# A change to a kernel

A Trainium2 kernel in raw Bass. Each change is traced through the code before it is run; then its result is given, and at the end why.

## The inputs

From the reference program:

~~~python
kernel_name = 'mk_conv_attn_hybrid_d2_conv_nhwc128_r2_4745e6'
~~~

The reference program's inputs, by name, type and shape:

~~~text
x: float32 [8, 32, 32, 64]
L0_conv_kernel: float32 [3, 3, 64, 64]
L0_conv_bias: float32 [64]
L0_conv_offset_w: float32 [3, 3, 64, 18]
L0_conv_offset_b: float32 [18]
L1_attn_Wq: float32 [64, 64]
L1_attn_bq: float32 [64]
L1_attn_Wk: float32 [64, 64]
L1_attn_bk: float32 [64]
L1_attn_Wv: float32 [64, 64]
L1_attn_bv: float32 [64]
L1_ffn_gate_w: float32 [32, 64]
L1_ffn_gate_b: float32 [32]
L1_ffn_weight1: float32 [32, 65, 256]
L1_ffn_weight2: float32 [32, 257, 64]
~~~

## The kernel

This version passes the check below. Parts that the changes do not touch are left out, as marked.

~~~python
from contextlib import ExitStack
import numpy as np
import concourse.bass as bass
from concourse import mybir
F32 = mybir.dt.float32
BF16 = mybir.dt.bfloat16
I32 = mybir.dt.int32
ALU = mybir.AluOpType
ACT = mybir.ActivationFunctionType
AX = mybir.AxisListType
B, H, W, C = 8, 32, 32, 64
T = H * W
P = 128
NT = T // P
BR = P // W
K = 3
NCH = NT + 1
HALO = 3
PR = 38
OCH = 2 * K * K
HB = 512
E, HID, TOP = 32, 256, 8
# ... lines 23 to 27 left out
NEG = -2.0 ** 43
ONE = 1
KINDS = 6
PW = BR * W
PIECES = T // PW
REACH = 5
# ... lines 34 to 49 left out
ACT_AT = dict(
# ... lines 51 to 54 left out
    rows=[-122, -118, -77, -72, -63, -59, -53, -48],
    half=[-50, 0],
# ... lines 57 to 87 left out
SP_AT = dict(
    second=[-160],
    tents=[-156],
# ... lines 91 to 94 left out
def constants():
    p = np.arange(P)
    r, w = p // W, p % W
    ident = np.eye(P)
    same = (p[:, None] // 2 == p[None, :] // 2) * 0.5
    diff = same * np.where(p[:, None] % 2 == 0, 1.0, -1.0)
    xbase = (w[:, None, None] + (np.arange(K) - 1)[None, :, None] - np.arange(W)[None, None, :]).reshape(P, -1)
    mask = np.where(p[None, :] > p[:, None], NEG, 0.0)
    half = np.full((P, NT), -0.5)
# ... lines 104 to 121 left out
def build(nc, dram, out):
    table, at = constants()
    x_blk = dram["x"].rearrange("b (t r) w c -> b (r w) t c", r=BR)
    near = nc.dram_tensor("near", (B, PIECES, K * K, KINDS * PW), F32, kind="Internal").ap()
    images = nc.dram_tensor("images", (B, C, T), F32, kind="Internal").ap()
    shifts = nc.dram_tensor("shifts", (B, P, 2 * P), F32, kind="Internal").ap()
    with ExitStack() as ctx:
        def sb(name, shape, dt=F32):
            return ctx.enter_context(nc.sbuf_tensor(name, shape, dt))
        def sem(name):
            return ctx.enter_context(nc.semaphore(name))
        const = sb("const", [P, table.shape[1]])
        def cst(name):
            return const[:, at[name][0]:at[name][1]]
# ... lines 136 to 140 left out
        s_past = sem("s_past")
        psum = ctx.enter_context(nc.psum_tensor("psum", [P, 8, HB], F32))
        ln2 = sb("ln2", [P, B, NT, C])
        logit_rows = sb("logits", [P, NG, T])
        logits = [logit_rows[:, g, :] for g in range(NG)]
        pm = sb("pm", [P, NG, T])
        with ExitStack() as conv:
# ... lines 148 to 151 left out
            img = csb("img", [P, 2, PR, W])
# ... lines 153 to 155 left out
            prep = Offsets(csb, csem, cst, psum, tok, img, flag, near, images, shifts, x_blk, s_past)
            convolve_and_attend(nc, dram, cst, const, at, psum, tok, x_blk, prep, near, images, shifts, img, flag, kern,
# ... lines 158 to 162 left out
        s_w = sem("s_w")
        lhs = sb("lhs", [C + 1, E, E])
        route(nc, dram, cst, psum, ln2, logits, pm, lhs, w1, w2, b2, pick, s_w, s_past)
        expert_out = sb("expert_out", [P, NG, GI, C])
        mlp(nc, cst, psum, w1, w2, b2, pick, s_w, lhs, expert_out)
        combine(nc, psum, tok, pm, expert_out, out)
class Offsets:
    def __init__(self, sb, sem, cst, psum, tok, img, flag, near, images, shifts, x_blk, s_past):
        self.cst, self.psum, self.tok, self.img, self.flag = cst, psum, tok, img, flag
        self.near, self.images, self.shifts, self.x_blk, self.s_past = near, images, shifts, x_blk, s_past
        self.ow_pair = sb("ow_pair", [P, K, 32])
        self.ow_last = sb("ow_last", [C, K, 32])
        self.ob = sb("ob", [P, 1])
        self.offT = sb("offT", [P, 2, P])
# ... lines 177 to 201 stand in the diff
        sync.wait_ge(self.s["off_sb"], b + 1)
        sync.dma_start(self.shifts[b].rearrange("p (h q) -> p h q", h=2), self.offT[:, :, :]).then_inc(self.s_shift[b % 2], 16)
# ... lines 204 to 213 stand in the diff
            ins = pe.transpose(self.psum[:, 0, q * P:(q + 1) * P],
                               self.tok[:, b, 2 * q:2 * q + 2, :].rearrange("p t c -> p (t c)"), self.cst("ident"))
        ins.then_inc(self.s["x_t"], 1)
    def keep_raw(self, eng, b, h):
        eng.wait_ge(self.s["x_t"], b + 1)
        if b >= 2:
# ... lines 220 to 231 stand in the diff
        dve.wait_ge(self.s["st"], 2 * b + 2)
# ... lines 233 to 268 stand in the diff
                pe.matmul(offP[32 * j:32 * j + 32, :].rearrange("m (h w) -> m h w", w=W)[:, :, a:z],
                          ow_pair[:, kx, :],
                          img[:, u, 8 * j + 2:8 * j + 10, a + kx - 1:z + kx - 1],
                          start=(n == 0), stop=False)
        for n, kx in enumerate((0, 2, 1)):
            a, z = max(0, 1 - kx), min(W, W + 1 - kx)
            for j in range(4):
                ins = pe.matmul(offP[32 * j:32 * j + 32, :].rearrange("m (h w) -> m h w", w=W)[:, :, a:z],
                                ow_last[:, kx, :],
                                img[0:C, u, 8 * j + 4:8 * j + 12, a + kx - 1:z + kx - 1],
                                start=False, stop=(n == K - 1))
        ins.then_inc(self.s["off_mm"], 1)
    def leave(self, act, b):
        act.wait_ge(self.s["off_mm"], b + 1)
        if b > 0:
            act.wait_ge(self.s["t_raw"], b)
            act.wait_ge(self.s_shift[(b - 1) % 2], 16 * ((b - 1) // 2 + 1))
            act.wait_ge(self.s["mx"], b)
        act.activation(self.offT[:, :, :], self.psum[:, 0, 0:2 * P].rearrange("p (h q) -> p h q", h=2), ACT.Identity,
                       bias=self.ob[:, 0:1]).then_inc(self.s["off_sb"], 1)
# ... lines 289 to 295 stand in the diff
                          kinds.unsqueeze(1).to_broadcast([P, 2, KINDS, PW]),
                          ALU.add).then_inc(self.s["t_raw"], 1)
        dve.tensor_reduce(self.mx[:, b:b + 1], self.offT[:, :, :], AX.XY, ALU.max,
                          apply_absolute_value=True).then_inc(self.s["mx"], 1)
    def tent(self, act, b, step):
        now = self.tents[:, :, PW:]
# ... lines 302 to 304 left out
        else:
            act.wait_ge(self.s["t_abs"], b + 1)
            act.activation(now, now, ACT.Relu, bias=1.0, scale=-1.0).then_inc(self.s["t_ok"], 1)
    def largest_of_all(self, dve):
        dve.wait_ge(self.s["mx"], B)
        dve.tensor_reduce(self.mx[:, B:B + 1], self.mx[:, 0:B], AX.X, ALU.max).then_inc(self.s["m1"], 1)
    def largest_in_row(self, pe):
        pe.wait_ge(self.s["m1"], 1)
        pe.transpose(self.psum[0:1, 0, 0:P], self.mx[:, B:B + 1], self.cst("ident")).then_inc(self.s["m2"], 1)
    def largest_shift(self, dve):
        dve.wait_ge(self.s["m2"], 1)
        dve.tensor_reduce(self.mrow[:, 0:1], self.psum[0:1, 0, 0:P].rearrange("p (j c) -> p j c", c=32)[:, :, 0:K * K],
                          AX.XY, ALU.max).then_inc(self.s["m3"], 1)
        dve.wait_ge(self.s["m3"], 1)
        dve.tensor_scalar(self.flag[:, :], self.mrow[:, 0:1], LIMIT, None, ALU.is_ge).then_inc(self.s["m4"], 1)
def convolve_and_attend(nc, dram, cst, const, at, psum, tok, x_blk, prep, near, images, shifts, img, flag, kern, kbias, wqk,
                        wv, bv, gate, ln2, logits, pm, s_past):
    ident, mask = cst("ident"), cst("mask")
    DEEP = 4
    XN = NT * K * K * W
    KX = K * W
    NG4 = B * PIECES
    STG, RING, ZRING = 3, 4, 3
    RROWS = RING * BR
    DIAG = (RROWS + 1) * W
    WN = K * REACH * RROWS * W
    with ExitStack() as ctx:
        def sb(name, shape, dt=F32):
            return ctx.enter_context(nc.sbuf_tensor(name, shape, dt))
        def sem(name):
            return ctx.enter_context(nc.semaphore(name))
        stage = sb("stage", [P, STG, K, KINDS, PW])
        wring = sb("wring", [P, WN + DIAG])
        zring = sb("zring", [P, ZRING, BR, K * C])
        conv_sb = sb("conv_sb", [P, HB])
        exact = sb("exact", [P, 2, 2, P], BF16)
        norm = Norm(sb, sem, cst, "an", s_past)
        norm2 = Norm(sb, sem, cst, "rn", s_past)
        ln = sb("ln", [P, 2, NT, C])
        channels = sb("channels", [P, T])
        lnT = channels[0:C + 1, :]
        rows4 = sb("rows4", [P, T // 4])
        qT = sb("qT", [P, T])
        kT = sb("kT", [P, T])
# ... lines 349 to 356 left out
        s = {n: sem("c_" + n) for n in names}
        s_const, s_rest, s_late = sem("s_const"), sem("s_rest"), sem("s_late")
        s_again = sem("c_again")
# ... lines 360 to 362 left out
        soon = (prep.ow_pair[:, :, :].rearrange("p a b -> p (a b)"), prep.ow_last[:, :, :].rearrange("p a b -> p (a b)"),
# ... lines 364 to 366 left out
        s_ones, s_exact = sem("c_ones"), sem("c_exact")
        f = {n: sem("f_" + n) for n in "both abs tx w_ok z_mm z_sb mm conv_ok xo".split()}
        s_stage = [sem(f"f_stage{n}") for n in range(STG)]
        flat_stage = stage.rearrange("p s k n q -> p (s k n q)")
        choice = Choice(sb, sem, "r0", logits[0], pm[:, 0, :], [flat_stage[:, n * T:(n + 1) * T] for n in range(3)])
# ... lines 372 to 418 left out
        def bank_free(pe, names, a, n, beside, lone=None):
# ... lines 420 to 423 left out
            if name == "turn":
                pe.wait_ge(prep.s["raw_lo"], b + 1)
                pe.wait_ge(prep.s["raw_hi"], b + 1)
            if name == "groups":
                pe.wait_ge(prep.s["gcp"], b + 1)
            if name == "offsets":
                pe.wait_ge(prep.s["off_sb"], b + 1)
            if name == "mix":
                pe.wait_ge(f["z_sb"], PIECES * b + i + 1)
            if name == "norm":
                pe.wait_ge(s["lnT"], ONE + b + 1)
# ... lines 435 to 447 left out
        def mix_piece(pe, m, bank, done):
            ks, cs = pieces[m]
            for n, c in enumerate(range(cs.start, cs.stop)):
                width = (ks.stop - ks.start) * K * C
                rhs = kp[:, 0:2, :] if ks.start == 0 else kp[:, 2, :]
                first = BR * c + ks.start
                ins = pe.matmul(psum[:, bank, n * width:(n + 1) * width],
                                img[:, 0, first:first + BR, :].rearrange("c r w -> c (r w)"), rhs,
                                start=True, stop=True)
            ins.then_inc(done, 1)
        def keep_piece(act, m, bank, done):
# ... lines 459 to 461 left out
            act.activation(mix[:, ks, cs, :], psum[:, bank, 0:n].rearrange("p (k c f) -> p k c f", **shape),
                           ACT.Copy).then_inc(done, 1)
# ... lines 464 to 469 left out
        def load_flag(eng):
            return eng.value_load(flag[0:1, 0:1], min_val=0, max_val=1)
        def image(a):
            return a if isinstance(a, int) else a - B
        def keep_logits(sync, a):
            g, r = divmod(a % B, GI)
            sync.wait_ge(s["lg_sb"], ONE + a + 1)
            for j in range(4):
                sync.dma_start(logits[g][E * r:E * r + E, j * (T // 4):(j + 1) * (T // 4)],
# ... lines 479 to 486 stand in the diff
                taps = near[b, p, K * kx:K * kx + K, :].rearrange("a n -> (a n)").unsqueeze(0)
                sync.dma_start(stage[W * kx:W * kx + W, q % STG].rearrange("p k n q -> p (k n q)"),
                               taps.to_broadcast([W, K * KINDS * PW])).then_inc(s_stage[q % STG], 16)
        def normed(a):
# ... lines 491 to 493 left out
        def pool_prepare(pool, b, n):
            if n in POOL_AT["normalise"]:
                prep.normalise(pool, b)
        def pool_attention(pool, a, n):
            if n in POOL_AT["centre"]:
                norm.centre(pool, tok[:, image(a)], a, s["ln"])
            if n in POOL_AT["norm"]:
# ... lines 501 to 503 left out
                pool.tensor_tensor(tok[:, image(a)], tok[:, image(a)], bv[:, :].unsqueeze(1).to_broadcast([P, NT, C]),
# ... lines 505 to 512 left out
        def column_tents(act, q, step):
            dx = stage[0:KX, q % STG, :, 0, :]
            if step == 0:
                act.wait_ge(s_stage[q % STG], K * 16 * (q // STG + 1))
                act.activation(dx, dx, ACT.Abs, bias=cst("negx")[0:KX, 0:1]).then_inc(f["abs"], 1)
            else:
                act.wait_ge(f["abs"], q + 1)
                act.activation(dx, dx, ACT.Relu, bias=1.0, scale=-1.0).then_inc(f["tx"], 1)
        def keep_rows(act, q):
# ... lines 522 to 524 left out
            act.activation(zring[0:KX, q % ZRING].rearrange("p (s e) f -> p e s f", e=2),
                           psum[0:KX, 0:2, 0:2 * K * C].rearrange("p e (s f) -> p e s f", s=2),
                           ACT.Copy).then_inc(f["z_sb"], 1)
        def conv_leave(act, b, half):
            act.wait_ge(f["mm"], 2 * PIECES * b + (10 if half == 0 else 2 * PIECES))
            if b > 0:
                act.wait_ge(f["xo"], b)
            rows = slice(C * half, C * half + C)
            act.activation(conv_sb[rows, :], psum[rows, 2 + half, :], ACT.Identity,
                           bias=kbias[rows, 0:1]).then_inc(f["conv_ok"], 1)
        def conv_sum(dve, b, half):
            rows, others = slice(C * half, C * half + C), slice(C - C * half, P - C * half)
            dve.wait_ge(f["conv_ok"], 2 * b + half + 1)
            dve.tensor_tensor(conv_sb[rows, :], psum[others, 2 + half, :], conv_sb[rows, :], ALU.add).then_inc(f["both"], 1)
        def act_leave(act, a, n):
# ... lines 540 to 543 left out
            act.activation(pT[:, t % DEEP, j * P:(j + nb) * P], psum[:, prob_bank(n, a), 0:nb * P],
                           ACT.Copy).then_inc(s["pe"], 1)
        def keep_channels(act, done):
            blocks = lnT[0:C, :].rearrange("c (q h p) -> c q h p", h=2, p=P)
            for h in range(2):
                ins = act.activation(blocks[:, :, h, :], psum[C * h:C * h + C, 4, :].rearrange("c (q p) -> c q p", p=P),
                                     ACT.Copy)
            ins.then_inc(done, 1)
        def act_prepare(act, b, n):
            if n in ACT_AT["raw"]:
                prep.keep_raw(act, b, 0)
            if n in ACT_AT["leave"]:
                prep.leave(act, b)
            if n in ACT_AT["tent"]:
                prep.tent(act, b, ACT_AT["tent"].index(n))
        def act_convolve(act, b, n):
# ... lines 560 to 563 left out
            if n in ACT_AT["rows"]:
                keep_rows(act, PIECES * b + ACT_AT["rows"].index(n))
            if n in ACT_AT["half"]:
                conv_leave(act, b, ACT_AT["half"].index(n))
        def act_attention(act, a, n):
            if n in ACT_AT["norm"]:
                act.wait_ge(s["xt"], ONE + a + 1)
                act.wait_ge(s["qk"], ONE + a)
                keep_channels(act, s["lnT"])
            if n in ACT_AT["query"]:
                act.wait_ge(s["qk"], ONE + a + 1)
                for h in range(2):
                    act.activation(qT[C * h:C * h + C, :], wide(0, a)[0:C, :], ACT.Copy, scale=scale).then_inc(s["q_sb"], 1)
            if n in ACT_AT["prob"]:
                act_leave(act, a, ACT_AT["prob"].index(n))
            if n in ACT_AT["exp"]:
                t = ACT_AT["exp"].index(n)
                act.wait_ge(s["mx"], ONE + a * NT + t + 1)
# ... lines 582 to 585 left out
                act.activation(prob[:, t % 2, 0:(t + 1) * P].rearrange("p (h k) -> p h k", k=row_half(t)),
                               score_rows(t, a), ACT.Exp,
                               bias=negmax[:, t:t + 1], accum_out=rsum[:, 0, t:t + 1]).then_inc(s["ex"], 1)
# ... lines 589 to 591 left out
            if n in ACT_AT["logits"]:
                act.wait_ge(s["lg"], ONE + a + 1)
                act.wait_ge(s["lg_ok"], ONE + 64 * a)
                act.activation(rows4[:, :], psum[:, 4, 0:T // 4], ACT.Copy).then_inc(s["lg_sb"], 1)
            if n in ACT_AT["out"]:
                act.wait_ge(s["pv"], ONE + (a + 1) * (NT // 2))
                act.wait_ge(s["ot"], ONE + a)
                act.activation(oT[:, :], psum[:, 7, :], ACT.Copy).then_inc(s["oT"], 1)
        def dve_prepare(dve, b, n):
            if n in DVE_AT["raw"]:
                prep.keep_raw(dve, b, 1)
            if n in DVE_AT["statistics"]:
# ... lines 604 to 609 stand in the diff
                    prep.largest_of_all(dve)
        def dve_convolve(dve, b, n):
            if n in DVE_AT["weights"]:
                g, ky = divmod(DVE_AT["weights"].index(n), K)
                weights(dve, PIECES * b + g, ky)
            if n in DVE_AT["sum"]:
                conv_sum(dve, b, DVE_AT["sum"].index(n))
            if n in DVE_AT["tokens"]:
                dve.wait_ge(f["xo"], b + 1)
                add_halves(dve, b, s["x1"])
                if b == B - 1:
                    prep.largest_shift(dve)
        def dve_attention(dve, a, n):
# ... lines 623 to 638 left out
            if n in DVE_AT["max"]:
                t = DVE_AT["max"].index(n)
                dve.wait_ge(s["sc"], ONE + 2 * (a * NT + t + 1))
                dve.tensor_reduce(negmax[:, t:t + 1], score_rows(t, a), AX.XY, ALU.max,
                                  negate=True).then_inc(s["mx"], 1)
# ... lines 644 to 646 left out
            if n in DVE_AT["weigh"]:
                dve.wait_ge(s["ot"], ONE + a + 1)
                dve.wait_ge(s["rs"], ONE + a + 1)
                for h in range(2):
                    dve.tensor_tensor(att[:, h::2, :], psum[:, 7 - h, 0:NT // 2 * C].rearrange("p (t f) -> p t f", f=C),
                                      rsum[:, 1, h::2].unsqueeze(2).to_broadcast([P, NT // 2, C]),
                                      ALU.mult).then_inc(s["at"], 1)
# ... lines 654 to 669 left out
        def weights(dve, q, ky):
            rows = wring[0:KX, 0:WN].rearrange("p (k d r) -> p k d r", k=K, d=REACH)
            place = slice(q % RING * PW, (q % RING + 1) * PW)
# ... lines 673 to 676 left out
            dve.tensor_tensor(rows[:, ky, :, place], stage[0:KX, q % STG, ky, 1:, :],
                              stage[0:KX, q % STG, ky, 0, :].unsqueeze(1).to_broadcast([KX, REACH, PW]),
                              ALU.mult).then_inc(f["w_ok"], 1)
        def pe_score(pe, a, t):
# ... lines 681 to 686 stand in the diff
            parts = 2 if t > 2 else 1
            n = half // parts
            for c in range(parts):
                for h in ((1,) if t == 0 else (1, 0)):
                    bank = score_bank(t, a) + (0 if t == 0 else h)
                    first = (0 if t == 0 else h * half) + c * n
# ... lines 693 to 696 left out
            for h in range(2):
                ins = pe.matmul(psum[:, score_bank(t, a) + (0 if t == 0 else 1), half - P:half], exact[C:P, h, 0, :],
                                exact[C:P, h, 1, :], start=False, stop=(h == 1))
            ins.then_inc(s["sc"], 1 if t > 0 else 2)
        def pe_turn_prob(pe, a, n):
            t, j, nb = chunks[n]
            pe.wait_ge(s["ex"], ONE + a * NT + t + 1)
            for m in range(nb):
                ins = pe.transpose(psum[:, prob_bank(n, a), m * P:(m + 1) * P],
                                   prob[:, t % 2, (j + m) * P:(j + m + 1) * P], ident)
# ... lines 707 to 718 left out
        def to_channels(pe, src, done):
            for q in range(NT // 2):
                ins = pe.transpose(psum[:, 4, q * P:(q + 1) * P],
                                   src[:, 2 * q:2 * q + 2, :].rearrange("p t c -> p (t c)"), ident)
            ins.then_inc(done, 1)
        def pe_prepare(pe, b, n):
            if n in PE_AT["turn"]:
                bank_free(pe, in_z, b, n, True)
                prep.to_channels(pe, b)
            if n in PE_AT["groups"]:
                bank_free(pe, in_z, b, n, True)
                prep.group_sums(pe, b)
            if n in PE_AT["offsets"]:
                bank_free(pe, in_z, b, n, True)
                if b == 0:
                    pe.wait_ge(s_rest, 16 * (1 + len(soon)))
                    pe.wait_ge(s_late, 16 * len(late))
                prep.offsets(pe, b)
        def pe_convolve(pe, b, n, touched):
# ... lines 738 to 740 left out
            if n in PE_AT["pair"]:
                i = PE_AT["pair"].index(n)
                conv_pair(pe, b, i, touched)
                if b == B - 1 and i == 2 * PIECES - 1:
                    pe.wait_ge(f["z_sb"], NG4)
                    prep.largest_in_row(pe)
            if n in PE_AT["back"]:
                conv_back(pe, b)
        def pe_attention(pe, a, n, beside=True):
            if n in PE_AT["norm"]:
                pe.wait_ge(s["ln"], ONE + a + 1)
                bank_free(pe, in_s, a, n, beside)
                pe.sem_inc(s_past, 1)
# ... lines 754 to 759 stand in the diff
                                    start=True, stop=True)
                ins.then_inc(s["qk"], 1)
            if n in PE_AT["score"]:
                t = PE_AT["score"].index(n)
# ... lines 764 to 778 left out
            if n in PE_AT["gate"]:
                pe.wait_ge(s["lnT2"], ONE + a + 1)
                bank_free(pe, in_s, a, n, beside)
                for j in range(4):
                    ins = pe.matmul(psum[E * j:E * j + E, 4, 0:T // 4], gate[:, :], lnT[:, j * (T // 4):(j + 1) * (T // 4)],
# ... lines 784 to 794 left out
        def mix_rows(pe, q):
            b, g = divmod(q, PIECES)
            for n in range(2):
                for kx in range(K):
                    for e in range(2):
                        row = HALO - e + BR * g + 2 * n + e
                        ins = pe.matmul(psum[W * kx:W * kx + W, e, n * K * C:(n + 1) * K * C],
                                        img[C * e:C * e + C, b % 2, row, :], kern[C * e:C * e + C, kx, :],
                                        start=True, stop=True)
            ins.then_inc(f["z_mm"], 1)
        def row_products(i, touched):
            found = []
            for ky in range(K):
                for half in range(2):
                    for e in range(2):
                        y = 2 * i + e
                        first = y - ky - 1
                        lo, hi = max(first, 16 * half), min(first + REACH, 16 * half + 16)
# ... lines 813 to 844 left out
        def fast_path_over(eng):
            eng.wait_ge(s["lg_ok"], ONE + 64 * B)
            eng.wait_ge(s["ln2"], ONE + B)
            eng.wait_ge(choice.s_tk, 1)
        def sync_again(sync):
# ... lines 850 to 854 left out
            for b in range(B):
                sync.wait_ge(s["g_x1"], ONE + b)
                sync.dma_start(prep.rows(0), images[b].rearrange("c (h w) -> c h w", w=W)).then_inc(s["g_img"], 16)
                sync.dma_start(img[C:P, 0, HALO - 1:HALO - 1 + H, :],
                               images[b].rearrange("c (h w) -> c h w", w=W)).then_inc(s["g_img"], 16)
                sync.dma_start(prep.offT[:, :, :], shifts[b].rearrange("p (h q) -> p h q", h=2)).then_inc(s["g_img"], 16)
# ... lines 861 to 876 left out
        def act_again(act):
            fast_path_over(act)
            with act.Fori(0, B) as b:
# ... lines 880 to 882 left out
                act.activation(slow_x, slow_x, ACT.Relu, bias=1.0, scale=-1.0).then_inc(s["g_tent"], 1)
# ... lines 884 to 888 left out
                with act.Fori(0, NT // 2) as jt:
                    for h in range(2):
# ... lines 891 to 894 left out
                        act.activation(gy, gy, ACT.Relu, bias=1.0, scale=-1.0).then_inc(s["g_y"], 1)
                        for k in range(K):
                            for c in range(NCH):
# ... lines 898 to 900 left out
                                act.activation(gT[:, c, :, :].rearrange("p x q -> p (x q)"),
                                               psum[:, 0, 0:K * P], ACT.Copy).then_inc(s["g_ev"], 1)
                        act.wait_ge(s["g_mm"], ONE + (bt + 1) * K)
                        act.activation(conv_sb[C * h:C * h + C, bass.ds(jt * P, P)], psum[0:C, 2, 0:P],
                                       ACT.Identity, bias=kbias[0:C, 0:1]).then_inc(s["g_conv"], 1)
# ... lines 906 to 909 left out
        def dve_again(dve):
            fast_path_over(dve)
            dve.wait_ge(s_again, 16 * (B + 1))
            with dve.Fori(0, B) as b:
# ... lines 914 to 921 left out
                with dve.Fori(0, NT) as t:
# ... lines 923 to 930 left out
                    for k in range(K):
                        for c in range(NCH):
                            dve.wait_ge(s["g_tp"], ONE + bt * K * NCH + (k * NCH + c))
                            dve.tensor_tensor(
# ... lines 935 to 937 left out
                                .to_broadcast([P, K, BR, W]), ALU.mult).then_inc(s["g_w"], 1)
# ... lines 939 to 948 left out
        def pe_again(pe):
            fast_path_over(pe)
            with pe.Fori(0, B) as b:
# ... lines 952 to 982 left out
                for q in range(4):
                    ins = pe.transpose(psum[:, 3, q * P:(q + 1) * P], conv_sb[:, q * P:(q + 1) * P], ident)
# ... lines 985 to 989 left out
        def unless_near(eng, again):
            eng.wait_ge(prep.s["m4"], 1)
            large = load_flag(eng)
            with eng.If(large < 1):
                eng.nop()
            with eng.Else():
                again(eng)
        touched = [set() for _ in range(B)]
        with nc.Block() as block:
            @block.sync
            def _(sync):
                for b in range(2):
                    prep.load(sync, b)
                for name, dst in zip(late_names, late):
                    sync.dma_start(dst, dram[name]).then_inc(s_late, 16)
                for b in range(2, B):
                    prep.load(sync, b)
                for x in starts[0::3]:
                    sync.sem_inc(x, ONE)
                for turn in turns(SP_AT):
                    for n in range(STEPS):
                        for b, at in images_at(SP_AT, turn, n):
                            if at in SP_AT["second"]:
                                prep.second_half(sync, b)
                            if at in SP_AT["tents"]:
                                prep.keep_tents(sync, b)
# ... lines 1016 to 1019 left out
                for n in range(2):
                    sync.wait_ge(prep.s_img[n], 16 * (B // 2))
                    sync.wait_ge(prep.s_shift[n], 16 * (B // 2))
                sync.wait_ge(s["lg_ok"], ONE + 64 * B)
                unless_near(sync, sync_again)
            @block.gpsimd
# ... lines 1026 to 1035 stand in the diff
                        for b, at in images_at(POOL_AT, turn, n):
                            pool_prepare(pool, b, at)
                            pool_attention(pool, b, at)
                unless_near(pool, pool_again)
            @block.scalar
            def _(act):
                act.dma_start(const[:, 0:early], dram["const"][:, 0:early]).then_inc(s_const, 16)
                act.dma_start(const[:, early:], dram["const"][:, early:]).then_inc(s_rest, 16)
# ... lines 1044 to 1049 stand in the diff
                            act_prepare(act, b, at)
                            act_convolve(act, b, at)
                            act_attention(act, b, at)
                            if b == B - 1 and at == ACT_CHOICE:
                                choice.exponentials(act)
                unless_near(act, act_again)
            @block.vector
            def _(dve):
# ... lines 1058 to 1067 stand in the diff
                            dve_prepare(dve, b, at)
                            dve_convolve(dve, b, at)
                            dve_attention(dve, b, at)
                            if b == B - 1 and at in DVE_CHOICE:
                                dve_choice(dve, DVE_CHOICE.index(at))
                unless_near(dve, dve_again)
# ... lines 1074 to 1081 stand in the diff
                            pe_prepare(pe, b, at)
                            pe_convolve(pe, b, at, touched[b])
                            pe_attention(pe, b, at)
                unless_near(pe, pe_again)
class Norm:
    def __init__(self, sb, sem, cst, tag, s_past):
        self.tmp = sb(tag + "_tmp", [P, 2, NT, C])
        self.small = sb(tag + "_small", [P, 3, NT])
        self.half = cst("half")
        self.s_past = s_past
        (self.s_sum, self.s_mean, self.s_xc, self.s_sq, self.s_var, self.s_eps,
         self.s_rstd) = (sem(f"{tag}_{n}") for n in ("sum", "mean", "xc", "sq", "var", "eps", "rstd"))
    def sums(self, dve, src, b):
        small = self.small
        dve.tensor_reduce(small[:, 0, :], src, AX.X, ALU.add).then_inc(self.s_sum, 1)
        dve.wait_ge(self.s_sum, b + 1)
        dve.tensor_scalar(small[:, 0, :], small[:, 0, :], -1.0 / C, None, ALU.mult).then_inc(self.s_mean, 1)
# ... lines 1099 to 1102 left out
    def centre(self, pool, src, b, done):
# ... lines 1104 to 1107 left out
        pool.tensor_tensor(xc, src, small[:, 0, :].unsqueeze(2).to_broadcast([P, NT, C]), ALU.add).then_inc(self.s_xc, 1)
        pool.wait_ge(self.s_xc, b + 1)
        pool.tensor_tensor(sq, xc, xc, ALU.mult).then_inc(self.s_sq, 1)
    def finish(self, pool, dst, b, done, free, uses):
# ... lines 1112 to 1114 left out
        pool.tensor_scalar(small[:, 2, :], small[:, 1, :], 1.0 / C, LN_EPS, ALU.mult, ALU.add).then_inc(self.s_eps, 1)
        pool.wait_ge(self.s_eps, b + 1)
        pool.tensor_tensor(small[:, 2, :], small[:, 2, :], self.half, ALU.pow).then_inc(self.s_rstd, 1)
        pool.wait_ge(self.s_rstd, b + 1)
        pool.wait_ge(free, uses)
        pool.tensor_tensor(dst, xc, small[:, 2, :].unsqueeze(2).to_broadcast([P, NT, C]), ALU.mult).then_inc(done, 1)
class Choice:
    def __init__(self, sb, sem, tag, logits, pm, work):
# ... lines 1123 to 1126 left out
        (self.s_mx, self.s_ex, self.s_rc, self.s_pr, self.s_top, self.s_rep,
         self.s_tk) = (sem(f"{tag}_{n}") for n in ("mx", "ex", "rc", "pr", "top", "rep", "tk"))
    def largest(self, dve):
        dve.tensor_reduce(self.nmx[:, :], self.logits, AX.X, ALU.max, negate=True).then_inc(self.s_mx, 1)
    def exponentials(self, act, run=0):
        act.wait_ge(self.s_mx, run + 1)
        act.activation(self.ex, self.logits, ACT.Exp, bias=self.nmx[:, 0:1],
                       accum_out=self.tsum[:, 0:1]).then_inc(self.s_ex, 1)
    def probabilities(self, dve, run=0):
# ... lines 1136 to 1138 left out
        dve.tensor_scalar(self.pr, self.ex, self.tsum[:, 1:2], None, ALU.mult).then_inc(self.s_pr, 1)
# ... lines 1140 to 1145 left out
    def keep(self, dve, run=0):
        dve.wait_ge(self.s_rep, run + 1)
        dve.scalar_tensor_tensor(self.pm, self.left, 0.0, self.pr, ALU.is_lt, ALU.mult).then_inc(self.s_tk, 1)
def route(nc, dram, cst, psum, ln2, logits, pm, lhs, w1, w2, b2, pick, s_w, s_past):
    ident = cst("ident")
    with ExitStack() as ctx:
        def sb(name, shape, dt=F32):
            return ctx.enter_context(nc.sbuf_tensor(name, shape, dt))
        def sem(name):
            return ctx.enter_context(nc.semaphore(name))
        work = sb("work", [P, 3, T])
        choice = Choice(sb, sem, "r1", logits[1], pm[:, 1, :], [work[:, n, :] for n in range(3)])
        takenT = sb("takenT", [P, NG, NT, P])
        s = {n: sem("r_" + n) for n in "pad tt tT po pT".split()}
        with nc.Block() as block:
# ... lines 1161 to 1181 left out
            def _(act):
                choice.exponentials(act)
                act.wait_ge(s["pad"], 2)
                for g in range(NG):
                    act.wait_ge(s["tt"], g + 1)
                    act.activation(takenT[:, g].rearrange("p a q -> p (a q)"),
                                   psum[:, 2 * g:2 * g + 2, :].rearrange("p a q -> p (a q)"),
                                   ACT.Copy).then_inc(s["tT"], 1)
                    act.wait_ge(s["po"], g + 1)
                    for h in range(2):
                        act.activation(lhs[0:C, :, g * GI + h:(g + 1) * GI:2].rearrange("c e q -> c q e"),
                                       psum[C * h:C * h + C, 4 + g, 0:GI // 2 * E]
                                       .rearrange("c (q e) -> c q e", e=E), ACT.Copy).then_inc(s["pT"], 1)
# ... lines 1195 to 1213 left out
def mlp(nc, cst, psum, w1, w2, b2, pick, s_w, lhs, expert_out):
    ident = cst("ident")
    QN = P // E
    NI = E // QN
    with ExitStack() as ctx:
        def sb(name, shape, dt=F32):
            return ctx.enter_context(nc.sbuf_tensor(name, shape, dt))
        def sem(name):
            return ctx.enter_context(nc.semaphore(name))
# ... lines 1223 to 1225 left out
        s = {n: sem("e_" + n) for n in "h gelu t hT o out moved zero kept".split()}
        layer1 = psum[:, 0:4, :].rearrange("p a q -> p (a q)").rearrange("p (i q) -> p i q", i=NI)
        with nc.Block() as block:
# ... lines 1229 to 1267 left out
            def _(dve):
# ... lines 1269 to 1277 left out
                for u in range(GI):
                    rows = slice(E * u, E * u + E)
                    dve.tensor_copy(expert_out[rows, :, u, :],
                                    psum[rows, 1, 0:NG * C].rearrange("p (g f) -> p g f", g=NG)).then_inc(s["kept"], 1)
# ... lines 1282 to 1285 left out
def combine(nc, psum, tok, pm, expert_out, out):
    pieces = [(g, h) for g in range(NG) for h in range(NT // 2)]
    out_tok = out.rearrange("b (t r) w c -> (r w) b t c", r=BR)
    with ExitStack() as ctx:
        def sem(name):
            return ctx.enter_context(nc.semaphore(name))
        s = {n: sem("f_" + n) for n in "y x st_sync st_act".split()}
        def store(eng, odd, done):
            for n, (g, h) in enumerate(pieces):
                images, t = slice(g * GI, (g + 1) * GI), 2 * h + odd
                eng.wait_ge(s["x"], n + 1)
                eng.dma_start(out_tok[:, images, t, :], tok[:, images, t, :]).then_inc(done, 16)
            eng.wait_ge(done, 16 * len(pieces))
# ... lines 1299 to 1324 left out
    for k, half in ((0, 0), (1, C), (2, 0)):
# ... lines 1326 to 1370 left out
~~~

## The check

Each version is built for the chip and then run in the instruction-level simulator with its race detector on. The run must end, and the outputs must be finite and agree with the reference within bounds. A version can fail by a data race, a semaphore race, a deadlock, NaN or inf, wrong values, a read of memory that it has not written, or a refusal by the build. The simulator fills memory that was never written with NaN and refuses most reads of bytes that still belong to an earlier tile.

## Change 1, to the kernel above

~~~diff
--- before.py
+++ after.py
@@ -177,25 +177,28 @@
         self.tents = sb("tents", [P, 2, KINDS * PW])
         self.st = sb("st", [C, 2, 6])
         self.mv = sb("mv", [C, 2])
-        self.gs = sb("gs", [C, 8])
+        self.gs = sb("gs", [P, 8])
         self.mx = sb("mx", [P, B + 1])
         self.mrow = sb("mrow", [1, 2])
         self.s_x = [sem(f"s_x{n}") for n in range(3)]
         self.s_up = [sem(f"s_up{n}") for n in range(2)]
         self.s_img = [sem(f"s_img{n}") for n in range(2)]
         self.s_shift = [sem(f"s_shift{n}") for n in range(2)]
-        self.s_near = sem("s_near")
+        self.s_near = [sem(f"s_near{n}") for n in range(4)]
         self.s = {n: sem("p_" + n) for n in ("pad0 x_t raw_lo raw_hi st mv grp gcp vv rs1 rstd nmr pn off_mm off_sb t_raw t_abs "
-                                             "t_ok mx m1 m2 m3 m4").split()}
+                                             "t_ok mx m1 m2 m3 m4 twin up0").split()}
     def rows(self, b):
         return self.img[0:C, b % 2, HALO:HALO + H, :]
-    def half_rows(self, b, h):
-        return self.rows(b).rearrange("c (q h r) w -> c q h (r w)", h=2, r=BR)[:, :, h, :]
+    def twin(self, b):
+        return self.img[C:P, b % 2, HALO - 1:HALO - 1 + H, :]
+    def half_rows(self, rows, h):
+        return rows.rearrange("c (q h r) w -> c q h (r w)", h=2, r=BR)[:, :, h, :]
     def load(self, sync, b):
         sync.dma_start(self.tok[:, b, :, :], self.x_blk[b]).then_inc(self.s_x[min(b, 2)], 16)
     def second_half(self, sync, b):
         sync.wait_ge(self.s["pn"], b + 1)
-        sync.dma_start(self.img[C:P, b % 2, HALO - 1:HALO - 1 + H, :], self.rows(b)).then_inc(self.s_up[b % 2], 16)
+        if b > 0:
+            sync.dma_start(self.twin(b), self.rows(b)).then_inc(self.s_up[b % 2], 16)
         sync.dma_start(self.images[b].rearrange("c (h w) -> c h w", w=W), self.rows(b)).then_inc(self.s_img[b % 2], 16)
     def keep_tents(self, sync, b):
         to = self.near[b]
@@ -204,10 +207,10 @@
         sync.wait_ge(self.s["t_ok"], b + 1)
         for j in range(4):
             place = to[2 * j:2 * j + 2].rearrange("h a n -> a h n")
-            sync.dma_start(place[:, :, PW:], self.tents[32 * j:32 * j + K * K, :, PW:]).then_inc(self.s_near, 16)
-            sync.dma_start(place[:, :, 0:PW], self.tents[32 * j + K * K:32 * j + OCH, :, 0:PW]).then_inc(self.s_near, 16)
-    def tents_kept(self, eng, b):
-        eng.wait_ge(self.s_near, 16 * 8 * (b + 1))
+            sync.dma_start(place[:, :, PW:], self.tents[32 * j:32 * j + K * K, :, PW:]).then_inc(self.s_near[j], 16)
+            sync.dma_start(place[:, :, 0:PW], self.tents[32 * j + K * K:32 * j + OCH, :, 0:PW]).then_inc(self.s_near[j], 16)
+    def tents_kept(self, eng, b, j):
+        eng.wait_ge(self.s_near[j], 16 * 2 * (b + 1))
     def to_channels(self, pe, b):
         pe.wait_ge(self.s_x[min(b, 2)], 16 if b < 2 else 16 * (B - 2))
         for q in range(NT // 2):
@@ -220,12 +223,22 @@
             eng.wait_ge(self.s_img[b % 2], 16 * (b // 2))
         src = self.psum[C * h:C * h + C, 0, :].rearrange("c (q n) -> c q n", n=P)
         if h == 0:
-            eng.activation(self.half_rows(b, h), src, ACT.Copy).then_inc(self.s["raw_lo"], 1)
+            ins = eng.activation(self.half_rows(self.rows(b), h), src, ACT.Copy)
         else:
-            eng.tensor_copy(self.half_rows(b, h), src).then_inc(self.s["raw_hi"], 1)
+            ins = eng.tensor_copy(self.half_rows(self.rows(b), h), src)
+        if b == 0:
+            ins.then_inc(self.s["twin"], 1)
+            if h == 0:
+                ins = eng.activation(self.half_rows(self.twin(b), h), src, ACT.Copy)
+            else:
+                ins = eng.tensor_copy(self.half_rows(self.twin(b), h), src)
+        ins.then_inc(self.s["raw_lo" if h == 0 else "raw_hi"], 1)
     def statistics(self, dve, b):
-        dve.wait_ge(self.s["raw_lo"], b + 1)
-        dve.wait_ge(self.s["raw_hi"], b + 1)
+        if b == 0:
+            dve.wait_ge(self.s["twin"], 2)
+        else:
+            dve.wait_ge(self.s["raw_lo"], b + 1)
+            dve.wait_ge(self.s["raw_hi"], b + 1)
         for n in range(2):
             dve.bn_stats(self.st[:, n, :], self.rows(b)[:, 16 * n:16 * n + 16, :].rearrange("c h w -> c (h w)")
                          ).then_inc(self.s["st"], 1)
@@ -233,36 +246,52 @@
         if b > 0:
             dve.wait_ge(self.s["grp"], b)
         dve.bn_aggr(self.mv[:, :], self.st[:, :, :]).then_inc(self.s["mv"], 1)
-    def group_place(self, b):
-        return self.psum[0:C, 0, 0:3]
+    def group_rows(self, b):
+        return slice(0, P if b == 0 else C)
     def group_sums(self, pe, b):
-        grp = self.group_place(b)
         pe.wait_ge(self.s["mv"], b + 1)
-        pe.matmul(grp[:, 0:2], self.cst("same")[0:C, 0:C], self.mv[:, :], start=True, stop=True)
-        pe.matmul(grp[:, 2:3], self.cst("diff")[0:C, 0:C], self.mv[:, 0:1], start=True, stop=True).then_inc(self.s["grp"], 1)
+        for c in range(0, self.group_rows(b).stop, C):
+            grp = self.psum[c:c + C, 0, 0:3]
+            pe.matmul(grp[:, 0:2], self.cst("same")[0:C, 0:C], self.mv[:, :], start=True, stop=True)
+            ins = pe.matmul(grp[:, 2:3], self.cst("diff")[0:C, 0:C], self.mv[:, 0:1], start=True, stop=True)
+        ins.then_inc(self.s["grp"], 1)
     def scales(self, dve, b):
-        gs = self.gs
+        gs = self.gs[self.group_rows(b), :]
         dve.wait_ge(self.s["grp"], b + 1)
         if b > 0:
             dve.wait_ge(self.s["pn"], b)
-        dve.tensor_copy(gs[:, 0:3], self.group_place(b)).then_inc(self.s["gcp"], 1)
+        dve.tensor_copy(gs[:, 0:3], self.psum[self.group_rows(b), 0, 0:3]).then_inc(self.s["gcp"], 1)
         dve.wait_ge(self.s["gcp"], b + 1)
         dve.scalar_tensor_tensor(gs[:, 3:4], gs[:, 2:3], gs[:, 2:3], gs[:, 1:2],
                                  ALU.mult, ALU.add).then_inc(self.s["vv"], 1)
     def normalise(self, pool, b):
-        gs = self.gs
+        gs = self.gs[self.group_rows(b), :]
         pool.wait_ge(self.s["vv"], b + 1)
         pool.sem_inc(self.s_past, 1)
         pool.tensor_scalar(gs[:, 3:4], gs[:, 3:4], GN_EPS, None, ALU.add).then_inc(self.s["rs1"], 1)
         pool.wait_ge(self.s["rs1"], b + 1)
-        pool.tensor_tensor(gs[:, 4:5], gs[:, 3:4], self.cst("half")[0:C, 0:1], ALU.pow).then_inc(self.s["rstd"], 1)
-        pool.wait_ge(self.s["rstd"], b + 1)
-        pool.tensor_scalar(self.rows(b), self.rows(b), gs[:, 0:1], gs[:, 4:5], ALU.subtract, ALU.mult).then_inc(self.s["pn"], 1)
+        pool.tensor_tensor(gs[:, 4:5], gs[:, 3:4], self.cst("half")[self.group_rows(b), 0:1], ALU.pow).then_inc(self.s["rstd"], 1)
+        if b > 0:
+            pool.wait_ge(self.s["rstd"], b + 1)
+            pool.tensor_scalar(self.rows(b), self.rows(b), gs[:, 0:1], gs[:, 4:5],
+                               ALU.subtract, ALU.mult).then_inc(self.s["pn"], 1)
+    def normalise_first(self, dve):
+        gs = self.gs
+        dve.wait_ge(self.s["raw_lo"], 1)
+        dve.wait_ge(self.s["raw_hi"], 1)
+        dve.wait_ge(self.s["rstd"], 1)
+        dve.tensor_scalar(self.rows(0), self.rows(0), gs[0:C, 0:1], gs[0:C, 4:5],
+                          ALU.subtract, ALU.mult).then_inc(self.s["pn"], 1)
+        dve.tensor_scalar(self.twin(0), self.twin(0), gs[C:P, 0:1], gs[C:P, 4:5],
+                          ALU.subtract, ALU.mult).then_inc(self.s["up0"], 1)
     def offsets(self, pe, b):
         img, ow_pair, ow_last = self.img, self.ow_pair, self.ow_last
         u, offP = b % 2, self.psum[:, 0, 0:2 * P]
         pe.wait_ge(self.s["pn"], b + 1)
-        pe.wait_ge(self.s_up[u], 16 * (b // 2 + 1))
+        if b == 0:
+            pe.wait_ge(self.s["up0"], 1)
+        else:
+            pe.wait_ge(self.s_up[u], 16 * (b // 2 + u))
         for n, kx in enumerate((1, 0, 2)):
             a, z = max(0, 1 - kx), min(W, W + 1 - kx)
             for j in range(4):
@@ -289,7 +318,8 @@
     def distances(self, dve, b):
         kinds = self.cst("kinds").rearrange("p (k n) -> p k n", k=KINDS)
         if b > 0:
-            self.tents_kept(dve, b - 1)
+            for j in range(4):
+                self.tents_kept(dve, b - 1, j)
         dve.wait_ge(self.s["off_sb"], b + 1)
         dve.tensor_tensor(self.tents[:, :, :].rearrange("p h (k n) -> p h k n", k=KINDS),
                           self.offT[:, :, :].unsqueeze(2).to_broadcast([P, 2, KINDS, PW]),
@@ -479,8 +509,8 @@
                                rows4[E * j:E * j + E, :]).then_inc(s["lg_ok"], 16)
         def load_piece(sync, q):
             b, p = divmod(q, PIECES)
-            if p == 0:
-                prep.tents_kept(sync, b)
+            if p % 2 == 0:
+                prep.tents_kept(sync, b, p // 2)
             if q >= STG:
                 sync.wait_ge(f["w_ok"], K * (q - STG + 1))
             for kx in range(K):
@@ -604,6 +634,12 @@
                 prep.statistics(dve, b)
             if n in DVE_AT["scales"]:
                 prep.scales(dve, b)
+                if b == 0:
+                    dve.wait_ge(s_rest, 16 * (1 + len(soon)))
+                    for h in range(2):
+                        dve.tensor_copy(exact[C:P, h, 0, :], ident[C * h:C * h + C, :]).then_inc(s_exact, 1)
+                        dve.tensor_copy(exact[C:P, h, 1, :], mask[C * h:C * h + C, :]).then_inc(s_exact, 1)
+                    prep.normalise_first(dve)
             if n in DVE_AT["distances"]:
                 prep.distances(dve, b)
                 if b == B - 1:
@@ -681,6 +717,7 @@
             if t == 0:
                 pe.wait_ge(s["q_sb"], ONE + 2 * (a + 1))
                 pe.wait_ge(s["k_sb"], ONE + 2 * (a + 1))
+                pe.wait_ge(s_exact, 4)
             if t == 1 and alone(a):
                 pe.wait_ge(prep.s["m3"], 1)
             half = row_half(t)
@@ -754,6 +791,7 @@
                 to_channels(pe, normed(a), s["xt"])
             if n in PE_AT["project"]:
                 pe.wait_ge(s["lnT"], ONE + a + 1)
+                pe.wait_ge(s_ones, 1)
                 bank_free(pe, in_s, a, n, beside)
                 for h in range(2):
                     ins = pe.matmul(psum[:, 4 + h, :], wqk[:, :], lnT[:, h * HB:(h + 1) * HB],
@@ -1026,10 +1064,8 @@
             def _(pool):
                 pool.memset(img[:, :, :, :], 0.0).then_inc(prep.s["pad0"], 1)
                 pool.wait_ge(prep.s["pad0"], 1)
-                pool.memset(lnT[C:C + 1, :], 1.0).then_inc(s_ones, 1)
                 for x in starts[1::3]:
                     pool.sem_inc(x, ONE)
-                pool.wait_ge(s_ones, 1)
                 pool.wait_ge(s_const, 16)
                 for turn in turns(POOL_AT):
                     for n in range(STEPS):
@@ -1044,6 +1080,9 @@
                 for name, dst in zip(soon_names, soon):
                     act.dma_start(dst, dram[name]).then_inc(s_rest, 16)
                 act.wait_ge(prep.s["pad0"], 1)
+                act.activation(lnT[C:C + 1, :], img[C:C + 1, 0, 0, 0:1].to_broadcast([1, T]), ACT.Identity,
+                               bias=1.0).then_inc(s_ones, 1)
+                act.wait_ge(s_ones, 1)
                 for turn in turns(ACT_AT):
                     for n in range(STEPS):
                         for b, at in images_at(ACT_AT, turn, n):
@@ -1058,10 +1097,6 @@
                 for x in starts[2::3]:
                     dve.sem_inc(x, ONE)
                 dve.wait_ge(prep.s["pad0"], 1)
-                dve.wait_ge(s_rest, 16 * (1 + len(soon)))
-                for h in range(2):
-                    dve.tensor_copy(exact[C:P, h, 0, :], ident[C * h:C * h + C, :]).then_inc(s_exact, 1)
-                    dve.tensor_copy(exact[C:P, h, 1, :], mask[C * h:C * h + C, :]).then_inc(s_exact, 1)
                 for turn in turns(DVE_AT):
                     for n in range(STEPS):
                         for b, at in images_at(DVE_AT, turn, n):
@@ -1074,8 +1109,6 @@
             @block.tensor
             def _(pe):
                 pe.wait_ge(s_const, 16)
-                pe.wait_ge(s_exact, 4)
-                pe.wait_ge(s_ones, 1)
                 for turn in turns(PE_AT):
                     for n in range(STEPS):
                         for b, at in images_at(PE_AT, turn, n):
~~~

### Trace

1. Hunks in order.
 - `gs` grows to [P, 8]. `s_near` becomes four semaphores. `twin` and `up0` are added. `half_rows` takes its rows. `second_half` skips the twin DMA for b=0.
 - `keep_tents`/`tents_kept` go per j.
 - `keep_raw(0)` also writes `twin(0)` from PSUM bank 0. `statistics(0)` waits on `twin`.
 - `group_sums(0)` also writes bank 0, partitions 64:128. `scales(0)`/`normalise(0)` use 128 rows. `normalise_first` moves to VectorE.
 - `offsets` waits `up0` or a shifted `s_up` count.
 - `distances` and `load_piece` wait per j.
 - The `exact` copies move into the scales step of b=0, and their PE wait moves to `pe_score` t==0. The `s_ones` wait moves to "project".
 - The ones row of `lnT` moves from a Pool memset to a ScalarE activation. The start-up waits go.

2. Do the four near semaphores count right? Each image adds 2*16 to each j; the wait is `16 * 2 * (b + 1)`: 32 at b=0, 128 at b=3, 256 at b=7. `place = to[2 * j:2 * j + 2]` holds pieces 2j and 2j+1, and `load_piece` waits at p=0,2,4,6 for j=0..3, so piece 5 is covered by j=2 at p=4. Could image b+1 raise a count early? `keep_tents(b+1)` needs `t_ok` of b+1, which needs `distances(b+1)`, which waits for all four of b. DVE also waits for all four before it rewrites `tents`. Closed.

3. Upper half counts. `s_up[0]` rises for b=2,4,6; `16 * (b // 2 + u)` gives 16, 32, 48. `s_up[1]` rises for b=1,3,5,7; the formula gives 16, 32, 48, 64. The counts agree. `s_img` still rises for every image, so `sync.wait_ge(prep.s_img[n], 16 * (B // 2))` is met.

4. Image 0 copies. ACT reads psum[0:64, 0] twice and writes every other block of four rows in img[0:64] rows 3..34 and in img[64:128] rows 2..33; DVE does the same from psum[64:128] for the other blocks. The two engines are in different quadrants of bank 0, so no collision follows by the Trainium skill's PSUM page. Both engines waited `pad0`, so the memset is ordered before. `twin` gets one increment from each engine and is waited at its total of 2; `rows(0)` is complete then. Is the second copy's end known? `normalise_first` waits `raw_lo` and `raw_hi` at 1, and each is attached to a twin write. The first copies are covered by the `twin` wait already made on DVE.

5. Does `group_sums(0)` overwrite bank 0 while a second copy reads it? `mv` now implies only `twin`, not `raw_lo`. DVE's second read precedes `bn_aggr` on its FIFO queue. For ACT, `bank_free(pe, in_z, b, n, True)` runs before "groups", and its "turn" branch waits `raw_lo` and `raw_hi` at b+1. The selection lines of `bank_free` are left out; the branch exists for the occupant just before, and the printed lines show no gap. The point stays slightly open.

6. New matmul outputs start at partition 64 with 64 rows, legal column positions. K is 64 from `same[0:C, 0:C]` and `mv`. The second matmul with `start=True` clears bits and not data, so columns 0:2 stay. `grp` rises once, on the last matmul. `gs[:, 0:3]` reads all 128 partitions, all now written.

7. Handover of `gs`. DVE raises `vv` to 1; Pool adds eps, waits `rs1`, writes column 4 and raises `rstd`. DVE waits `rstd` at 1, then reads columns 0 and 4, with `gcp` waited for column 0. The `half` constant is sliced to 128 rows; `Norm` uses it on all P partitions too. At b=1 `scales` waits `pn` at 1 before writing gs[0:64]; the twin's scalars in gs[64:128] are never rewritten.

8. `pn` is now raised by two engines. Can Pool's rise for b=1 satisfy the wait for b=0? Pool's b=1 work waits `vv` at 2, raised by DVE after its own `pn` wait at 1. DVE's increment is ordered first. `rstd` at 2 follows the same chain. No semaphore race.

9. Cycle check. DVE stops at scales(0) for Pool's normalise(0), which needs `vv` (raised earlier by DVE), `s_const` and `pad0`. It stops also for `raw_lo` and `s_rest`, whose producers on ACT precede. PE's next step, offsets(0), needs `pn` and `up0`, both from this DVE step. Nothing there needs a later DVE action.

10. Ones row. Input is img[64, 0, 0, 0]. Twin rows start at 2, so this stays the memset's zero; Identity with bias 1.0 gives 1. ACT waited `pad0`. Input [1, 1] broadcast to [1, 1024] and output `lnT[C:C + 1, :]` both start at partition 64. Immediate bias 1.0 also occurs in the Relu calls. The first PE read is "project", which now waits `s_ones`; "gate" follows it on the same queue.

11. Removed PE waits. `s_exact` had implied `s_rest`. Before offsets(0), PE uses `tok` under `s_x`, and `ident`, `same` and `diff` under `s_const`; offsets(0) itself waits `s_rest`. The value of `early` is left out, so which columns are in the first DMA is not shown; the PE's own `s_const` wait makes sense only for these. Pool's `half` likewise.

12. `exact`: DVE writes it after `s_rest`, four increments. PE reads it in scores, where t==0 carries `q_sb` and `k_sb`, the first block's waits, so `s_exact` at 4 precedes every read. DVE reads `ident` after `grp`, which comes from a PE that waited `s_const`. Other DVE constants (`kinds`) are used after scales(0).

13. Later overwrite of twin(0). The DMA for b=2 waits `pn` at 3, behind `x_t` of image 2 on PE, which follows offsets(0) and its `up0` wait. Ordered against the DVE write. The images DMA of b=0 waits `pn` at 1, so it reads finished rows.

14. No certain fault was found. The riskiest access is the second ACT read of bank 0 in `keep_raw(0)` against `group_sums(0)`, closed by `pe.wait_ge(prep.s["raw_lo"], b + 1)` in `bank_free`; next is the constant split hidden in `early`. The forecast is a pass, with a data race or an unwritten constant as the remaining risk.

Verdict before the run: it passes the check (chance of passing: 82 in 100).

### Result

The version passed the check. It also gave the right result on a Trainium2 chip.

## Why change 1 passed

A near version failed with a data race:

~~~text
RaceCondition: Single-core race (core 0)
WRITE(img) without proper synchronization with prior op READ(img) which is Activation instruction #6, but this WRITE is only synchronized with Activation instructions through #0.
Prior Instruction I-1045 : ACT Activation wait:S[p_pad0]>=1 out=[dt.float32@channels_set+65536:[[1024, 1], [1, 1024]]] in=[dt.float32@img_set+155648:[[2432, 1], [1, 1024]], 1, 1, 0] func=ActivationFunctionType.Identity  update:S[c_ones]++1
Current Instruction I-2735 : DVE TensorCopy out=[dt.float32@img_set+155840:[[2432, 64], [256, 4], [1, 128]]] in=[dt.float32@psum_set+262144:[[4096, 64], [1, 512]]]  update:S[p_raw_hi]++1
~~~

From that version to this one:

~~~diff
--- before.py
+++ after.py
@@ -1081,6 +1081,7 @@
                     act.dma_start(dst, dram[name]).then_inc(s_rest, 16)
                 act.wait_ge(prep.s["pad0"], 1)
-                act.activation(lnT[C:C + 1, :], img[C:C + 1, :, :, :].rearrange("c u h w -> c (u h w)")[:, 0:T], ACT.Identity,
+                act.activation(lnT[C:C + 1, :], img[C:C + 1, 0, 0, 0:1].to_broadcast([1, T]), ACT.Identity,
                                bias=1.0).then_inc(s_ones, 1)
+                act.wait_ge(s_ones, 1)
                 for turn in turns(ACT_AT):
                     for n in range(STEPS):
~~~

The easiest place to break is the new ones row. It reads `img` on ScalarE while the first image's new second copy writes `img` partitions 64:128.

With `pe.wait_ge(s_ones, 1)` removed from the start of the PE block, `x_t` no longer implies that the ones row is done. DVE's `keep_raw` waits only for `x_t`, so nothing orders its twin write behind the ScalarE read.

The near version read elements 0 to 1023 of partition 64. Its message places the read at 155648 = 64 × 2432 and the DVE write at 155840, which is 192 elements on: 2 × 32 for row 2, plus 4 × 32 for `h == 1`. The ranges overlap, and the DVE write is synchronized with Activation only through #0, while the read is #6.

Here `img[C:C + 1, 0, 0, 0:1].to_broadcast([1, T])` reads element 0 only. `twin` covers rows 2 to 33, elements 64 to 1087, so the two never meet, and the `pad0` zero plus bias 1.0 gives 1.

The added `act.wait_ge(s_ones, 1)` holds back only ScalarE's later work and what waits for that work. DVE's second copy in `keep_raw` waits for `x_t` from PE, so in the printed lines this wait does not hold it back. The deciding rule, that overlapping accesses on two engines, at least one of them a write, must be ordered, as by a wait, comes from the message and from the skill's overview page. The narrowed read without the added wait is not run.

The trace in hindsight. The forecast was right. Step 10 decided it for the ones row: "Twin rows start at 2, so this stays the memset's zero". It used this for the value and did not say that it also removes the race with DVE, and step 14 ranked other accesses as riskiest. Step 5 rested on the left-out selection in `bank_free`, step 11 on the unprinted `early`, and steps 9 and 13 on PE order from unprinted tables. The clean run settles, for the checker, the doubts of steps 5 and 11: no race on bank 0 and no unwritten constant was reported.

To carry over. When a start-up fill is moved to another engine with a borrowed buffer as its input, and start-up waits are removed, compare the exact elements it reads with every later write to that buffer, the filling engine's own included, and find a wait or an explicit drain wherever they overlap.
